# A change to a kernel

A Trainium2 kernel in Tile. Each change is traced through the code before it is run; then its result is given, and at the end why.

## The inputs

The reference program's inputs, by name, type and shape:

~~~text
x: float32 [64, 256, 256]
ctx_1024: float32 [64, 120, 256]
g_xattn: float32 [2]
g_ffn: float32 [2]
L0_xattn_Wq: float32 [1024, 256]
L0_xattn_Wk: float32 [1024, 256]
L0_xattn_Wv: float32 [1024, 256]
L0_xattn_Wo: float32 [256, 1024]
L0_xattn_bo: float32 [256]
L0_ffn_gate_w: float32 [256, 8]
L0_ffn_gate_b: float32 [8]
L0_ffn_expert_w: float32 [8, 256, 256]
L0_ffn_expert_b: float32 [8, 256]
L1_xattn_wq: float32 [256, 256]
L1_xattn_bq: float32 [256]
L1_xattn_wk: float32 [256, 256]
L1_xattn_bk: float32 [256]
L1_xattn_wv: float32 [256, 256]
L1_xattn_bv: float32 [256]
L1_xattn_wo: float32 [256, 256]
L1_xattn_bo: float32 [256]
L1_ffn_router_indices: int32 [512, 2]
L1_ffn_routing_weights: float32 [512, 8]
L1_ffn_gate_up_proj: float32 [8, 256, 512]
L1_ffn_gate_up_proj_bias: float32 [8, 512]
L1_ffn_down_proj: float32 [8, 256, 256]
L1_ffn_down_proj_bias: float32 [8, 256]
~~~

## The kernel

This version passes the check below.

~~~python
from contextlib import ExitStack
from itertools import product
import concourse.bass as bass
import concourse.tile as tile
from concourse import mybir
from concourse.masks import make_identity
from concourse._compat import with_exitstack
F32 = mybir.dt.float32
I32 = mybir.dt.int32
AF = mybir.ActivationFunctionType
ALU = mybir.AluOpType
AX = mybir.AxisListType
P = 128
D = 256
NQ = 256
NK = 120
NB = 2
NT = NB * NQ // P
TOK = NB * NQ
CTX = NB * NK
H0, D0 = 16, 64
H1, D1 = 16, 16
NC0 = H0 * D0 // P
NE = 8
VW = 2 * D1
EPS = 1e-5
THRESHOLD = 0.1
ALPHA = 1.702
LIMIT = 7.0
@with_exitstack
def kernel_body(
    ctx: ExitStack,
    tc: tile.TileContext,
    x,
    ctxT,
    g,
    wqT0,
    wkT0,
    wvT0,
    woT0,
    bo0,
    gate_w,
    gate_b,
    expert_w,
    expert_b,
    wq1,
    bq1,
    wk1,
    bk1,
    wv1,
    bv1,
    wo1,
    bo1,
    ridx,
    rw,
    gu_w,
    gu_b,
    dn_w,
    dn_b,
    out,
    n_groups,
):
    nc = tc.nc
    PSUM = bass.MemoryType.PSUM
    const = ctx.enter_context(tc.tile_pool(name="const", bufs=1))
    wp = ctx.enter_context(tc.tile_pool(name="weights", bufs=1))
    xp = ctx.enter_context(tc.tile_pool(name="x", bufs=3))
    cp = ctx.enter_context(tc.tile_pool(name="ctx", bufs=3))
    lnp = ctx.enter_context(tc.tile_pool(name="ln", bufs=2))
    xnp = ctx.enter_context(tc.tile_pool(name="xn", bufs=1))
    t4 = ctx.enter_context(tc.tile_pool(name="t4", bufs=4))
    qp = ctx.enter_context(tc.tile_pool(name="q", bufs=2))
    kp = ctx.enter_context(tc.tile_pool(name="k", bufs=2))
    vp = ctx.enter_context(tc.tile_pool(name="v", bufs=2))
    exp_f = ctx.enter_context(tc.tile_pool(name="exp_f", bufs=4))
    exp_b = ctx.enter_context(tc.tile_pool(name="exp_b", bufs=4))
    atp = ctx.enter_context(tc.tile_pool(name="attnT", bufs=8))
    aop = ctx.enter_context(tc.tile_pool(name="ao", bufs=1))
    bdp = ctx.enter_context(tc.tile_pool(name="bd", bufs=2))
    sm = ctx.enter_context(tc.tile_pool(name="small", bufs=4))
    ps_s = ctx.enter_context(tc.tile_pool(name="ps_s", bufs=2, space=PSUM))
    ps_m = ctx.enter_context(tc.tile_pool(name="ps_m", bufs=4, space=PSUM))
    def mm_psum():
        return ps_m.tile([P, 512], F32, tag="mm", name="mm")
    def t_psum():
        return ps_m.tile([P, 512], F32, tag="mm", name="tp")
    xv = x.rearrange("(b p c) d -> p b (c d)", p=P, c=NQ // P)
    ov = out.rearrange("(b p c) d -> p b (c d)", p=P, c=NQ // P)
    ctxv = ctxT.rearrange("(k p) n -> p k n", p=P)
    def load_group(gi):
        xt = xp.tile([P, NT, D], F32, tag="x", name="xt")
        nc.sync.dma_start(
            out=xt.rearrange("p (b c) d -> p b (c d)", b=NB),
            in_=xv[:, gi * NB : (gi + 1) * NB, :],
        )
        ct = cp.tile([P, 2, CTX], F32, tag="ct", name="ct")
        nc.sync.dma_start(out=ct, in_=ctxv[:, :, gi * CTX : (gi + 1) * CTX])
        return xt, ct
    first = load_group(0)
    def weight(ap, name, k):
        n = ap.shape[-1]
        t = wp.tile([P, k, n], F32, tag=name, name=name)
        nc.sync.dma_start(out=t, in_=ap.rearrange("(k p) n -> p k n", p=P))
        return t
    def rows(ap, name):
        n = ap.shape[-1]
        t = const.tile([P, n], F32, tag=name, name=name)
        nc.sync.dma_start(out=t, in_=ap.partition_broadcast(P))
        return t
    def plain(ap, name, dtype=F32):
        t = const.tile(list(ap.shape), dtype, tag=name, name=name)
        nc.sync.dma_start(out=t, in_=ap)
        return t
    ident = const.tile([P, P], F32, tag="ident", name="ident")
    make_identity(nc, ident)
    mhalf = const.tile([P, NT], F32, tag="mhalf", name="mhalf")
    nc.gpsimd.memset(mhalf, -0.5)
    wk0_s = weight(wkT0, "wk0", 2)
    wv0_s = weight(wvT0, "wv0", 2)
    wq0_s = weight(wqT0, "wq0", 2)
    g_s = rows(g, "g")
    bo0_s = rows(bo0, "bo0")
    wo0_s = weight(woT0, "wo0", NC0)
    gw_s = weight(gate_w, "gw", 2)
    gb_s = rows(gate_b, "gb")
    ew_s = wp.tile([P, 2, NE, D], F32, tag="ew", name="ew")
    for k in range(2):
        nc.sync.dma_start(
            out=ew_s[:, k], in_=expert_w[:, k * P : (k + 1) * P, :].rearrange("e p n -> p e n")
        )
    def padded(ap, name):
        t = const.tile([P, ap.shape[-1]], F32, tag=name, name=name)
        nc.gpsimd.memset(t, 0.0)
        nc.sync.dma_start(out=t[: ap.shape[0], :], in_=ap)
        return t
    eb_s = padded(expert_b, "eb")
    wT = const.tile([P, TOK], F32, tag="wT", name="wT")
    nc.gpsimd.memset(wT, 0.0)
    wq1_s = weight(wq1, "wq1", 2)
    wk1_s = weight(wk1, "wk1", 2)
    wv1_s = weight(wv1, "wv1", 2)
    wo1_s = weight(wo1, "wo1", 2)
    bq1_s = plain(bq1, "bq1")
    bk1_s = plain(bk1, "bk1")
    bv1_s = rows(bv1, "bv1")
    bo1_s = rows(bo1, "bo1")
    tg = const.tile([P, 4], F32, tag="tg", name="tg")
    nc.scalar.activation(tg, g_s, AF.Tanh)
    tg_x0, tg_x1, tg_f0, tg_f1 = (tg[:, i : i + 1] for i in range(4))
    nc.vector.tensor_scalar(bo0_s, bo0_s, tg_x0, None, ALU.mult)
    nc.vector.tensor_scalar(bo1_s, bo1_s, tg_x1, None, ALU.mult)
    hmask8 = const.tile([P, 8], F32, tag="hmask8", name="hmask8")
    nc.gpsimd.memset(hmask8, 1.0)
    nc.gpsimd.affine_select(
        out=hmask8, in_=hmask8, compare_op=ALU.is_ge, fill=0.0,
        base=0, pattern=[[-D1, 8]], channel_multiplier=1,
    )
    nc.gpsimd.affine_select(
        out=hmask8, in_=hmask8, compare_op=ALU.is_ge, fill=0.0,
        base=D1 - 1, pattern=[[D1, 8]], channel_multiplier=-1,
    )
    hmask = const.tile([P, 2], F32, tag="hmask", name="hmask")
    nc.gpsimd.tensor_tensor(hmask, hmask8[:, 0:2], hmask8[:, 2:4], ALU.add)
    nc.gpsimd.tensor_tensor(hmask, hmask, hmask8[:, 4:6], ALU.add)
    nc.gpsimd.tensor_tensor(hmask, hmask, hmask8[:, 6:8], ALU.add)
    vsp = []
    for i in range(2):
        t = const.tile([NK, NB, H1 // 2, 2 * VW], F32, tag=f"vsp{i}", name=f"vsp{i}")
        nc.gpsimd.memset(t, 0.0)
        vsp.append(t)
    def layernorm_T(xt):
        st = lnp.tile([P, NT, 6], F32, tag="st", name="st")
        mv = lnp.tile([P, NT, 2], F32, tag="mv", name="mv")
        for t in range(NT):
            nc.vector.bn_stats(out=st[:, t, :], in_=xt[:, t, :])
            nc.vector.bn_aggr(out=mv[:, t, :], in_=st[:, t, :])
        rstd = lnp.tile([P, NT], F32, tag="rstd", name="rstd")
        nc.gpsimd.tensor_scalar(rstd, mv[:, :, 1], EPS, None, ALU.add)
        nc.gpsimd.tensor_tensor(rstd, rstd, mhalf, ALU.pow)
        yield 0.5
        xn = xnp.tile([P, NT, D], F32, tag="xn", name="xn")
        for t in range(NT):
            nc.vector.tensor_scalar(
                xn[:, t, :], xt[:, t, :], mv[:, t, 0:1], rstd[:, t : t + 1],
                ALU.subtract, ALU.mult,
            )
        yield 0.5
        xnT = t4.tile([P, 2, TOK], F32, tag="t4", name="xnT")
        for k in range(2):
            tp = t_psum()
            for t in range(NT):
                nc.tensor.transpose(
                    tp[:, t * P : (t + 1) * P], xn[:, t, k * P : (k + 1) * P], ident
                )
            nc.scalar.copy(xnT[:, k, :], tp)
            yield 0.5
        return xnT
    def softmax(sp, scale, pool):
        sv = sp[:, :, : 4 * NK].rearrange("p j (c n) -> p j c n", n=NK)
        mx = sm.tile([P, 2, 4], F32, tag="mx", name="mx")
        nc.vector.tensor_reduce(mx, sv, AX.X, ALU.max)
        ex = pool.tile([P, 2, 4, NK], F32, tag="ex", name="ex")
        nc.vector.tensor_tensor(
            ex, sv, mx.unsqueeze(3).to_broadcast([P, 2, 4, NK]), ALU.subtract
        )
        nc.scalar.activation(ex, ex, AF.Exp, scale=scale)
        s = sm.tile([P, 2, 4], F32, tag="sum", name="sum")
        nc.vector.tensor_reduce(s, ex, AX.X, ALU.add)
        nc.vector.reciprocal(s, s)
        nc.gpsimd.tensor_tensor(
            ex, ex, s.unsqueeze(3).to_broadcast([P, 2, 4, NK]), ALU.mult
        )
        return ex
    def score_psum():
        return [ps_s.tile([P, 2, 512], F32, tag="sp", name="sp") for _ in range(2)]
    def transposed(blocks):
        tp = t_psum()
        for o, block in enumerate(blocks):
            nc.tensor.transpose(tp[:NK, o * P : (o + 1) * P], block, ident)
        aT = atp.tile([NK, 2, NQ], F32, tag="aT", name="aT")
        nc.scalar.copy(aT.rearrange("p j n -> p (j n)"), tp[:NK, :])
        return aT
    def project_out(xt, ts, aoT, w, n, gate):
        ps = mm_psum()
        for i in range(2):
            for c in range(n):
                nc.tensor.matmul(
                    ps[:, i * D : (i + 1) * D],
                    lhsT=aoT[:, c, i * P : (i + 1) * P],
                    rhs=w[:, c, :],
                    start=(c == 0),
                    stop=(c == n - 1),
                )
            if n > 2 and i == 0:
                yield 0.43 * n
        xs = xt[:, ts : ts + 2, :].rearrange("p t d -> p (t d)")
        nc.vector.scalar_tensor_tensor(xs, ps, gate, xs, ALU.mult, ALU.add)
        yield 0.43 * n
    def add_bias(xt, gated_bias):
        nc.gpsimd.tensor_tensor(
            xt, xt, gated_bias.unsqueeze(1).to_broadcast([P, NT, D]), ALU.add
        )
    def context0(ct):
        kT = kp.tile([P, NC0, CTX], F32, tag="kT", name="kT", bufs=1)
        for c2 in range(NC0 // 2):
            ps = mm_psum()
            for i in range(2):
                c = c2 * 2 + i
                for k in range(2):
                    nc.tensor.matmul(
                        ps[:, i * CTX : (i + 1) * CTX],
                        lhsT=wk0_s[:, k, c * P : (c + 1) * P],
                        rhs=ct[:, k, :],
                        start=(k == 0),
                        stop=(k == 1),
                    )
            nc.scalar.copy(
                kT[:, c2 * 2 : c2 * 2 + 2, :].rearrange("p c n -> p (c n)"), ps[:, : 2 * CTX]
            )
            yield 1.6
        vs = []
        for b in range(NB):
            v = vp.tile([NK, H0 * D0], F32, tag="v0", name="v0")
            for n in range(2):
                ps = mm_psum()
                for k in range(2):
                    nc.tensor.matmul(
                        ps[:NK, :],
                        lhsT=ct[:, k, b * NK : (b + 1) * NK],
                        rhs=wv0_s[:, k, n * 512 : (n + 1) * 512],
                        start=(k == 0),
                        stop=(k == 1),
                    )
                nc.scalar.copy(v[:, n * 512 : (n + 1) * 512], ps[:NK, :])
                yield 1.7
            vs.append(v)
        return kT, vs
    def attention0(xt, xnT, kT, vs):
        nch = NC0 // 2
        def queries(b, hf):
            qT = qp.tile([P, nch, NQ], F32, tag="qT", name="qT")
            for c2 in range(nch // 2):
                ps = mm_psum()
                for i in range(2):
                    c = hf * nch + c2 * 2 + i
                    for k in range(2):
                        nc.tensor.matmul(
                            ps[:, i * NQ : (i + 1) * NQ],
                            lhsT=wq0_s[:, k, c * P : (c + 1) * P],
                            rhs=xnT[:, k, b * NQ : (b + 1) * NQ],
                            start=(k == 0),
                            stop=(k == 1),
                        )
                nc.scalar.copy(
                    qT[:, c2 * 2 : c2 * 2 + 2, :].rearrange("p c n -> p (c n)"), ps
                )
                yield 1.7
            return qT
        def scores(b, hf, qT):
            sps = score_psum()
            for u in (1, 0):
                for i in range(2):
                    ci = u * 2 + i
                    for t, j in product(range(2), range(2)):
                        o = (t * 2 + i) * NK
                        r = slice(j * D0, (j + 1) * D0)
                        nc.tensor.matmul(
                            sps[u][:, j, o : o + NK],
                            lhsT=qT[r, ci, t * P : (t + 1) * P],
                            rhs=kT[r, hf * nch + ci, b * NK : (b + 1) * NK],
                            start=True,
                            stop=True,
                        )
            exs = {u: softmax(sps[u], D0**-0.5, exp_f) for u in (1, 0)}
            yield 1.8
            return exs
        def attend(b, hf, exs, aoT):
            aTs = {}
            for c in reversed(range(nch)):
                ex = exs[c // 2]
                aTs[c] = transposed(
                    [ex[:, j, t * 2 + c % 2, :] for j in range(2) for t in range(2)]
                )
                yield 0.45
            pss = [mm_psum() for _ in range(nch // 2)]
            for c in range(nch):
                for j in range(2):
                    h = 2 * (hf * nch + c) + j
                    nc.tensor.matmul(
                        pss[c // 2][j * D0 : (j + 1) * D0, c % 2 * NQ : (c % 2 + 1) * NQ],
                        lhsT=vs[b][:, h * D0 : (h + 1) * D0],
                        rhs=aTs[c][:, j, :],
                        start=True,
                        stop=True,
                    )
            for c2 in range(nch // 2):
                c = hf * nch + c2 * 2
                nc.scalar.copy(
                    aoT[:, c : c + 2, :], pss[c2].rearrange("p (i n) -> p i n", i=2)
                )
            yield 2.2
        def finish(b, hf, exs):
            yield from attend(b, hf, exs, aoT[b])
            if hf == 1:
                yield from project_out(xt, b * 2, aoT[b], wo0_s, NC0, tg_x0)
        add_bias(xt, bo0_s)
        aoT = {}
        before = None
        for b in range(NB):
            aoT[b] = aop.tile([P, NC0, NQ], F32, tag="ao0", name="ao0")
            for hf in range(2):
                qT = yield from queries(b, hf)
                exs = yield from scores(b, hf, qT)
                if before is not None:
                    yield from finish(*before)
                before = (b, hf, exs)
        yield from finish(*before)
    def add_weighted_bias(xt, w, bias):
        tp = t_psum()
        for t in range(NT):
            nc.tensor.transpose(tp[:NE, t * P : (t + 1) * P], w[:, t, :], ident)
        nc.scalar.copy(wT[:NE, :], tp[:NE, :])
        yield 0.5
        for tt in range(NT // 2):
            ps = mm_psum()
            for i in range(2):
                t = tt * 2 + i
                nc.tensor.matmul(
                    ps[:, i * D : (i + 1) * D],
                    lhsT=wT[:, t * P : (t + 1) * P],
                    rhs=bias,
                    start=True,
                    stop=True,
                )
            xs = xt[:, tt * 2 : tt * 2 + 2, :].rearrange("p t d -> p (t d)")
            nc.vector.tensor_tensor(xs, ps, xs, ALU.add)
            yield 0.9
    def ffn0(xt):
        xnT = yield from layernorm_T(xt)
        ps = mm_psum()
        for t in range(NT):
            for k in range(2):
                nc.tensor.matmul(
                    ps[:, t * NE : (t + 1) * NE],
                    lhsT=xnT[:, k, t * P : (t + 1) * P],
                    rhs=gw_s[:, k, :],
                    start=(k == 0),
                    stop=(k == 1),
                )
        full = [P, NT, NE]
        w = sm.tile(full, F32, tag="w", name="w")
        s = sm.tile([P, NT], F32, tag="ws", name="ws")
        z = sm.tile([P, NT], F32, tag="wz", name="wz")
        wide = s.unsqueeze(2).to_broadcast(full)
        nc.vector.tensor_tensor(
            w, ps[:, : NT * NE].rearrange("p (t e) -> p t e", t=NT),
            gb_s.unsqueeze(1).to_broadcast(full), ALU.add,
        )
        nc.vector.tensor_reduce(s, w, AX.X, ALU.max)
        nc.vector.tensor_tensor(w, w, wide, ALU.subtract)
        nc.scalar.activation(w, w, AF.Exp)
        yield 1.8
        nc.vector.tensor_reduce(s, w, AX.X, ALU.add)
        nc.vector.reciprocal(s, s)
        nc.vector.tensor_tensor(w, w, wide, ALU.mult)
        nc.vector.scalar_tensor_tensor(w, w, THRESHOLD, w, ALU.is_ge, ALU.mult)
        nc.vector.tensor_reduce(s, w, AX.X, ALU.add)
        nc.vector.tensor_scalar(z, s, 0.0, None, ALU.is_equal)
        nc.vector.tensor_tensor(s, s, z, ALU.add)
        nc.vector.reciprocal(s, s)
        nc.vector.tensor_tensor(w, w, wide, ALU.mult)
        nc.vector.tensor_scalar(w, w, tg_f0, None, ALU.mult)
        yield 1.0
        for t in range(NT):
            for e2 in range(NE // 2):
                ps = mm_psum()
                for k in range(2):
                    nc.tensor.matmul(
                        ps,
                        lhsT=xnT[:, k, t * P : (t + 1) * P],
                        rhs=ew_s[:, k, e2 * 2 : e2 * 2 + 2, :].rearrange("p e n -> p (e n)"),
                        start=(k == 0),
                        stop=(k == 1),
                    )
                for i in range(2):
                    e = e2 * 2 + i
                    nc.vector.scalar_tensor_tensor(
                        xt[:, t, :], ps[:, i * D : (i + 1) * D], w[:, t, e : e + 1],
                        xt[:, t, :], ALU.mult, ALU.add,
                    )
                yield 1.7
            if t == 0:
                yield from add_weighted_bias(xt, w, eb_s)
    def context1(ct, v):
        ps = mm_psum()
        for m in range(2):
            for k in range(2):
                nc.tensor.matmul(
                    ps[:, m * CTX : (m + 1) * CTX],
                    lhsT=wk1_s[:, k, m * P : (m + 1) * P],
                    rhs=ct[:, k, :],
                    start=(k == 0),
                    stop=(k == 1),
                )
        kT = kp.tile([P, 2, CTX], F32, tag="kT1", name="kT1", bufs=1)
        for m in range(2):
            nc.scalar.activation(
                kT[:, m, :], ps[:, m * CTX : (m + 1) * CTX], AF.Identity,
                bias=bk1_s[:, m : m + 1],
            )
        yield 1.6
        ps = mm_psum()
        for b in range(NB):
            for k in range(2):
                nc.tensor.matmul(
                    ps[:NK, b * D : (b + 1) * D],
                    lhsT=ct[:, k, b * NK : (b + 1) * NK],
                    rhs=wv1_s[:, k, :],
                    start=(k == 0),
                    stop=(k == 1),
                )
        pv = ps[:NK, :].rearrange("p (b r i d) -> p b r i d", b=NB, i=2, d=D1)
        bv = bv1_s[:NK, :].rearrange("p (r i d) -> p r i d", i=2, d=D1)
        for i in range(2):
            for b in range(NB):
                o = i * (VW + D1)
                nc.vector.tensor_tensor(
                    v[:, b, :, o : o + D1], pv[:, b, :, i, :], bv[:, :, i, :], ALU.add
                )
        yield 1.7
        return kT
    def attention1(xt, kT, v):
        xnT = yield from layernorm_T(xt)
        qT = t4.tile([P, 2, TOK], F32, tag="t4", name="qT1")
        for m in range(2):
            ps = mm_psum()
            for k in range(2):
                nc.tensor.matmul(
                    ps,
                    lhsT=wq1_s[:, k, m * P : (m + 1) * P],
                    rhs=xnT[:, k, :],
                    start=(k == 0),
                    stop=(k == 1),
                )
            nc.scalar.activation(qT[:, m, :], ps, AF.Identity, bias=bq1_s[:, m : m + 1])
            yield 1.7
        aoT = t4.tile([P, 2, TOK], F32, tag="t4", name="ao1")
        add_bias(xt, bo1_s)
        def scores(b, m):
            kbd = bdp.tile([P, 2, NK], F32, tag="kbd", name="kbd")
            nc.gpsimd.tensor_tensor(
                kbd,
                kT[:, m, b * NK : (b + 1) * NK].unsqueeze(1).to_broadcast([P, 2, NK]),
                hmask.unsqueeze(2).to_broadcast([P, 2, NK]),
                ALU.mult,
            )
            sps = score_psum()
            for t in range(2):
                o = b * NQ + t * P
                for r in range(4):
                    rows = slice(r * VW, (r + 1) * VW)
                    nc.tensor.matmul(
                        sps[r // 2][:, r % 2, t * 2 * NK : (t + 1) * 2 * NK],
                        lhsT=qT[rows, m, o : o + P],
                        rhs=kbd[rows].rearrange("p h n -> p (h n)"),
                        start=True,
                        stop=True,
                    )
            exs = [softmax(sp, D1**-0.5, exp_b) for sp in sps]
            yield 1.0
            return exs
        def attend(b, m, exs):
            aTs = []
            for r in range(4):
                ex = exs[r // 2]
                aTs.append(
                    transposed([ex[:, r % 2, t * 2 + i, :] for i in range(2) for t in range(2)])
                )
                yield 0.45
            ps = mm_psum()
            for i in range(2):
                for r in reversed(range(4)):
                    nc.tensor.matmul(
                        ps[r * VW : (r + 1) * VW, :NQ],
                        lhsT=v[:, b, m * 4 + r, i * VW : (i + 1) * VW],
                        rhs=aTs[r][:, i, :],
                        start=(i == 0),
                        stop=(i == 1),
                    )
            nc.scalar.copy(aoT[:, m, b * NQ : (b + 1) * NQ], ps[:, :NQ])
            yield 1.2
        def finish(b, m, exs):
            yield from attend(b, m, exs)
            if m == 1:
                yield from project_out(
                    xt, b * 2, aoT[:, :, b * NQ : (b + 1) * NQ], wo1_s, 2, tg_x1
                )
        before = None
        for b in range(NB):
            for m in range(2):
                exs = yield from scores(b, m)
                if before is not None:
                    yield from finish(*before)
                before = (b, m, exs)
        yield from finish(*before)
    def ffn1(xt):
        shape = [P, NT, NE]
        idx = sm.tile([P, NT, 2], I32, tag="idx", name="idx", bufs=1)
        rws = sm.tile(shape, F32, tag="rws", name="rws", bufs=1)
        for b in range(NB):
            tb = slice(b * NQ, (b + 1) * NQ)
            nc.sync.dma_start(
                out=idx[:, b * 2 : b * 2 + 2, :], in_=ridx[tb, :].rearrange("(p c) k -> p c k", p=P)
            )
            nc.sync.dma_start(
                out=rws[:, b * 2 : b * 2 + 2, :], in_=rw[tb, :].rearrange("(p c) e -> p c e", p=P)
            )
        gub_s = plain(gu_b, "gub")
        dnb_s = padded(dn_b, "dnb")
        lane_i = sm.tile([P, NE], I32, tag="lane_i", name="lane_i", bufs=1)
        nc.gpsimd.iota(lane_i, pattern=[[1, NE]], base=0, channel_multiplier=0)
        lane = sm.tile([P, NE], F32, tag="lane", name="lane", bufs=1)
        nc.vector.tensor_copy(lane, lane_i)
        idxf = sm.tile([P, NT, 2], F32, tag="idxf", name="idxf", bufs=1)
        nc.vector.tensor_copy(idxf, idx)
        w = sm.tile(shape, F32, tag="w1", name="w1", bufs=1)
        hit = sm.tile(shape, F32, tag="hit", name="hit", bufs=1)
        for k, o in enumerate((w, hit)):
            nc.vector.tensor_tensor(
                o, lane.unsqueeze(1).to_broadcast(shape),
                idxf[:, :, k : k + 1].to_broadcast(shape), ALU.is_equal,
            )
        nc.vector.tensor_tensor(w, w, hit, ALU.add)
        nc.vector.tensor_tensor(w, w, rws, ALU.mult)
        nc.vector.tensor_scalar(w, w, tg_f1, None, ALU.mult)
        xnT = yield from layernorm_T(xt)
        yield from add_weighted_bias(xt, w, dnb_s)
        for e in range(NE):
            gu = exp_b.tile([P, 2, 2, D], F32, tag="ex", name="gu")
            nc.sync.dma_start(out=gu, in_=gu_w[e].rearrange("(k p) s n -> p k s n", p=P))
            dn = cp.tile([P, 2, D], F32, tag="ct", name="dn")
            nc.sync.dma_start(out=dn, in_=dn_w[e].rearrange("(k p) n -> p k n", p=P))
            hT = t4.tile([P, 2, TOK], F32, tag="t4", name="hT")
            for m in range(2):
                pss = []
                for s in range(2):
                    ps = mm_psum()
                    for k in range(2):
                        nc.tensor.matmul(
                            ps,
                            lhsT=gu[:, k, s, m * P : (m + 1) * P],
                            rhs=xnT[:, k, :],
                            start=(k == 0),
                            stop=(k == 1),
                        )
                    pss.append(ps)
                gate = atp.tile([P, TOK], F32, tag="aT", name="gate")
                up = atp.tile([P, TOK], F32, tag="aT", name="up")
                sig = atp.tile([P, TOK], F32, tag="aT", name="sig")
                nc.vector.tensor_scalar(
                    gate, pss[0], gub_s[:, e, 0, m : m + 1], LIMIT, ALU.add, ALU.min
                )
                nc.vector.tensor_scalar(
                    up, pss[1], gub_s[:, e, 1, m : m + 1], LIMIT, ALU.add, ALU.min
                )
                nc.vector.tensor_scalar(up, up, -LIMIT, 1.0, ALU.max, ALU.add)
                nc.scalar.activation(sig, gate, AF.Sigmoid, scale=ALPHA)
                nc.vector.tensor_tensor(gate, gate, sig, ALU.mult)
                nc.vector.tensor_tensor(hT[:, m, :], up, gate, ALU.mult)
                yield 3.4
            for tt in range(NT // 2):
                ps = mm_psum()
                for i in range(2):
                    t = tt * 2 + i
                    for m in range(2):
                        nc.tensor.matmul(
                            ps[:, i * D : (i + 1) * D],
                            lhsT=hT[:, m, t * P : (t + 1) * P],
                            rhs=dn[:, m, :],
                            start=(m == 0),
                            stop=(m == 1),
                        )
                for i in range(2):
                    t = tt * 2 + i
                    nc.vector.scalar_tensor_tensor(
                        xt[:, t, :], ps[:, i * D : (i + 1) * D], w[:, t, e : e + 1],
                        xt[:, t, :], ALU.mult, ALU.add,
                    )
                yield 1.7
    def front(xt, ct):
        xnT = yield from layernorm_T(xt)
        kT, vs = yield from context0(ct)
        yield from attention0(xt, xnT, kT, vs)
    def back(gi, xt, ct):
        kT = yield from context1(ct, vsp[gi % 2])
        yield from ffn0(xt)
        yield from attention1(xt, kT, vsp[gi % 2])
        if gi == 0:
            yield from ffn1(xt)
        nc.sync.dma_start(
            out=ov[:, gi * NB : (gi + 1) * NB, :],
            in_=xt.rearrange("p (b c) d -> p b (c d)", b=NB),
        )
    def together(*stages):
        live = [[0.0, i, g, total] for i, (g, total) in enumerate(stages)]
        while live:
            s = min(live)
            try:
                s[0] += next(s[2]) / s[3]
            except StopIteration:
                live.remove(s)
    FRONT, BACK, FIRST = 66.0, 63.0, 105.0
    loaded = {0: first}
    for gi in range(n_groups + 1):
        stages = []
        if gi + 1 < n_groups:
            loaded[gi + 1] = load_group(gi + 1)
        if gi > 0:
            stages.append((back(gi - 1, *loaded.pop(gi - 1)), FIRST if gi == 1 else BACK))
        if gi < n_groups:
            stages.append((front(*loaded[gi]), FRONT))
        together(*stages)
def _laid_out(i):
    import numpy as np
    c = np.ascontiguousarray
    a = {k: np.asarray(v) for k, v in i.items()}
    def columns(v):
        return c(v.reshape(-1, P).T)
    gu = a["L1_ffn_gate_up_proj"]
    gub = a["L1_ffn_gate_up_proj_bias"]
    return {
        "x": c(a["x"].reshape(-1, D)),
        "ctxT": c(a["ctx_1024"].reshape(-1, D).T),
        "g": np.concatenate([a["g_xattn"], a["g_ffn"]]),
        "wqT0": c(a["L0_xattn_Wq"].T),
        "wkT0": c(a["L0_xattn_Wk"].T),
        "wvT0": c(a["L0_xattn_Wv"].T),
        "woT0": c(a["L0_xattn_Wo"].T),
        "bo0": c(a["L0_xattn_bo"]),
        "gate_w": c(a["L0_ffn_gate_w"]),
        "gate_b": c(a["L0_ffn_gate_b"]),
        "expert_w": c(a["L0_ffn_expert_w"]),
        "expert_b": c(a["L0_ffn_expert_b"]),
        "wq1": c(a["L1_xattn_wq"]),
        "bq1": columns(a["L1_xattn_bq"]),
        "wk1": c(a["L1_xattn_wk"]),
        "bk1": columns(a["L1_xattn_bk"]),
        "wv1": c(a["L1_xattn_wv"]),
        "bv1": c(a["L1_xattn_bv"]),
        "wo1": c(a["L1_xattn_wo"]),
        "bo1": c(a["L1_xattn_bo"]),
        "ridx": c(a["L1_ffn_router_indices"]),
        "rw": c(a["L1_ffn_routing_weights"]),
        "gu_w": c(gu.reshape(NE, D, D, 2).transpose(0, 1, 3, 2)),
        "gu_b": c(gub.reshape(NE, 2, P, 2).transpose(2, 0, 3, 1)),
        "dn_w": c(a["L1_ffn_down_proj"]),
        "dn_b": c(a["L1_ffn_down_proj_bias"]),
    }
def _program(arrays, n_tokens, n_groups):
    import concourse.bacc as bacc
    nc = bacc.Bacc("TRN2", target_bir_lowering=False, num_devices=1)
    args = [
        nc.dram_tensor(f"in_{k}", v.shape, mybir.dt.from_np(v.dtype), kind="ExternalInput").ap()
        for k, v in arrays.items()
    ]
    args.append(nc.dram_tensor("out_x", (n_tokens, D), F32, kind="ExternalOutput").ap())
    with tile.TileContext(nc) as tc:
        kernel_body(tc, *args, n_groups=n_groups)
    return nc
def kernel(**inputs):
    from concourse.bass_utils import run_bass_kernel_spmd
    arrays = _laid_out(inputs)
    n = arrays["x"].shape[0]
    nc = _program(arrays, n, n // TOK)
    r = run_bass_kernel_spmd(nc, [{f"in_{k}": v for k, v in arrays.items()}], core_ids=[0])
    return r.results[0]["out_x"].reshape(n // NQ, NQ, D)
~~~

## The check

Each version is built for the chip and then run in the instruction-level simulator with its race detector on. The run must end, and the outputs must be finite and agree with the reference within bounds. A version can fail by a data race, a semaphore race, a deadlock, NaN or inf, wrong values, a read of memory that it has not written, or a refusal by the build. The simulator fills memory that was never written with NaN and refuses most reads of bytes that still belong to an earlier tile. Tile gives a tile its slot at its first write; tiles of one tag take their slots in the order in which the code first writes them, while other ready work may be reordered; a deadlock over slots is found when the kernel is built.

## Change 1, to the kernel above

~~~diff
--- before.py
+++ after.py
@@ -23,6 +23,7 @@
 NC0 = H0 * D0 // P
 NE = 8
 VW = 2 * D1
+EW = 32
 EPS = 1e-5
 THRESHOLD = 0.1
 ALPHA = 1.702
@@ -64,8 +65,8 @@
     PSUM = bass.MemoryType.PSUM
     const = ctx.enter_context(tc.tile_pool(name="const", bufs=1))
     wp = ctx.enter_context(tc.tile_pool(name="weights", bufs=1))
-    xp = ctx.enter_context(tc.tile_pool(name="x", bufs=3))
-    cp = ctx.enter_context(tc.tile_pool(name="ctx", bufs=3))
+    xp = ctx.enter_context(tc.tile_pool(name="x", bufs=4))
+    cp = ctx.enter_context(tc.tile_pool(name="ctx", bufs=4))
     lnp = ctx.enter_context(tc.tile_pool(name="ln", bufs=2))
     xnp = ctx.enter_context(tc.tile_pool(name="xn", bufs=1))
     t4 = ctx.enter_context(tc.tile_pool(name="t4", bufs=4))
@@ -96,7 +97,9 @@
         ct = cp.tile([P, 2, CTX], F32, tag="ct", name="ct")
         nc.sync.dma_start(out=ct, in_=ctxv[:, :, gi * CTX : (gi + 1) * CTX])
         return xt, ct
-    first = load_group(0)
+    order = list(range(1, n_groups))
+    order.insert(max(len(order) - 2, 0), 0)
+    first = load_group(order[0])
     def weight(ap, name, k):
         n = ap.shape[-1]
         t = wp.tile([P, k, n], F32, tag=name, name=name)
@@ -121,21 +124,27 @@
     g_s = rows(g, "g")
     bo0_s = rows(bo0, "bo0")
     wo0_s = weight(woT0, "wo0", NC0)
-    gw_s = weight(gate_w, "gw", 2)
-    gb_s = rows(gate_b, "gb")
+    gw_s = wp.tile([P, 2, EW], F32, tag="gw", name="gw")
+    nc.gpsimd.memset(gw_s, 0.0)
+    nc.sync.dma_start(out=gw_s[:, :, :NE], in_=gate_w.rearrange("(k p) n -> p k n", p=P))
+    gb_s = const.tile([P, 1], F32, tag="gb", name="gb")
+    nc.gpsimd.memset(gb_s, 0.0)
+    for t in range(NT):
+        nc.sync.dma_start(out=gb_s[t * EW : t * EW + NE, :], in_=gate_b)
     ew_s = wp.tile([P, 2, NE, D], F32, tag="ew", name="ew")
     for k in range(2):
         nc.sync.dma_start(
             out=ew_s[:, k], in_=expert_w[:, k * P : (k + 1) * P, :].rearrange("e p n -> p e n")
         )
-    def padded(ap, name):
-        t = const.tile([P, ap.shape[-1]], F32, tag=name, name=name)
+    def strips(ap, name):
+        t = const.tile([P, 2, D], F32, tag=name, name=name)
         nc.gpsimd.memset(t, 0.0)
-        nc.sync.dma_start(out=t[: ap.shape[0], :], in_=ap)
-        return t
-    eb_s = padded(expert_b, "eb")
-    wT = const.tile([P, TOK], F32, tag="wT", name="wT")
-    nc.gpsimd.memset(wT, 0.0)
+        for i in range(NT):
+            nc.sync.dma_start(out=t[i * EW : i * EW + NE, i % 2, :], in_=ap)
+        return t.rearrange("p i d -> p (i d)")
+    eb_s = strips(expert_b, "eb")
+    w_s = const.tile([P, NT, EW], F32, tag="w_s", name="w_s")
+    nc.gpsimd.memset(w_s, 0.0)
     wq1_s = weight(wq1, "wq1", 2)
     wk1_s = weight(wk1, "wk1", 2)
     wv1_s = weight(wv1, "wv1", 2)
@@ -357,47 +366,43 @@
         yield from finish(*before)
     def add_weighted_bias(xt, w, bias):
         tp = t_psum()
-        for t in range(NT):
-            nc.tensor.transpose(tp[:NE, t * P : (t + 1) * P], w[:, t, :], ident)
-        nc.scalar.copy(wT[:NE, :], tp[:NE, :])
-        yield 0.5
-        for tt in range(NT // 2):
-            ps = mm_psum()
-            for i in range(2):
-                t = tt * 2 + i
-                nc.tensor.matmul(
-                    ps[:, i * D : (i + 1) * D],
-                    lhsT=wT[:, t * P : (t + 1) * P],
-                    rhs=bias,
-                    start=True,
-                    stop=True,
-                )
-            xs = xt[:, tt * 2 : tt * 2 + 2, :].rearrange("p t d -> p (t d)")
-            nc.vector.tensor_tensor(xs, ps, xs, ALU.add)
-            yield 0.9
+        nc.tensor.transpose(tp[:, :P], w.rearrange("p t e -> p (t e)"), ident)
+        wT = lnp.tile([P, P], F32, tag="wT", name="wT")
+        nc.scalar.copy(wT, tp[:, :P])
+        yield 0.2
+        pss = [mm_psum() for _ in range(2)]
+        for h in range(2):
+            r = slice(h * 2 * EW, (h + 1) * 2 * EW)
+            nc.tensor.matmul(pss[h], lhsT=wT[r, :], rhs=bias[r, :], start=True, stop=True)
+        for h in range(2):
+            xs = xt[:, h * 2 : h * 2 + 2, :].rearrange("p t d -> p (t d)")
+            nc.vector.tensor_tensor(xs, pss[h], xs, ALU.add)
+        yield 1.2
     def ffn0(xt):
         xnT = yield from layernorm_T(xt)
         ps = mm_psum()
-        for t in range(NT):
-            for k in range(2):
+        for k in range(2):
+            for t in range(NT):
                 nc.tensor.matmul(
-                    ps[:, t * NE : (t + 1) * NE],
-                    lhsT=xnT[:, k, t * P : (t + 1) * P],
-                    rhs=gw_s[:, k, :],
+                    ps[t * EW : (t + 1) * EW, :P],
+                    lhsT=gw_s[:, k, :],
+                    rhs=xnT[:, k, t * P : (t + 1) * P],
                     start=(k == 0),
                     stop=(k == 1),
                 )
+        lg = lnp.tile([P, P], F32, tag="lg", name="lg")
+        nc.scalar.activation(lg, ps[:, :P], AF.Identity, bias=gb_s)
+        yield 0.6
+        tp = t_psum()
+        nc.tensor.transpose(tp[:, :P], lg, ident)
+        logits = tp[:, :P].rearrange("p (t e) -> p t e", t=NT)[:, :, :NE]
         full = [P, NT, NE]
-        w = sm.tile(full, F32, tag="w", name="w")
+        w = w_s[:, :, :NE]
         s = sm.tile([P, NT], F32, tag="ws", name="ws")
         z = sm.tile([P, NT], F32, tag="wz", name="wz")
         wide = s.unsqueeze(2).to_broadcast(full)
-        nc.vector.tensor_tensor(
-            w, ps[:, : NT * NE].rearrange("p (t e) -> p t e", t=NT),
-            gb_s.unsqueeze(1).to_broadcast(full), ALU.add,
-        )
-        nc.vector.tensor_reduce(s, w, AX.X, ALU.max)
-        nc.vector.tensor_tensor(w, w, wide, ALU.subtract)
+        nc.vector.tensor_reduce(s, logits, AX.X, ALU.max)
+        nc.vector.tensor_tensor(w, logits, wide, ALU.subtract)
         nc.scalar.activation(w, w, AF.Exp)
         yield 1.8
         nc.vector.tensor_reduce(s, w, AX.X, ALU.add)
@@ -430,7 +435,7 @@
                     )
                 yield 1.7
             if t == 0:
-                yield from add_weighted_bias(xt, w, eb_s)
+                yield from add_weighted_bias(xt, w_s, eb_s)
     def context1(ct, v):
         ps = mm_psum()
         for m in range(2):
@@ -556,14 +561,16 @@
                 out=rws[:, b * 2 : b * 2 + 2, :], in_=rw[tb, :].rearrange("(p c) e -> p c e", p=P)
             )
         gub_s = plain(gu_b, "gub")
-        dnb_s = padded(dn_b, "dnb")
+        dnb_s = strips(dn_b, "dnb")
         lane_i = sm.tile([P, NE], I32, tag="lane_i", name="lane_i", bufs=1)
         nc.gpsimd.iota(lane_i, pattern=[[1, NE]], base=0, channel_multiplier=0)
         lane = sm.tile([P, NE], F32, tag="lane", name="lane", bufs=1)
         nc.vector.tensor_copy(lane, lane_i)
         idxf = sm.tile([P, NT, 2], F32, tag="idxf", name="idxf", bufs=1)
         nc.vector.tensor_copy(idxf, idx)
-        w = sm.tile(shape, F32, tag="w1", name="w1", bufs=1)
+        w_r = sm.tile([P, NT, EW], F32, tag="w1", name="w1", bufs=1)
+        nc.gpsimd.memset(w_r, 0.0)
+        w = w_r[:, :, :NE]
         hit = sm.tile(shape, F32, tag="hit", name="hit", bufs=1)
         for k, o in enumerate((w, hit)):
             nc.vector.tensor_tensor(
@@ -574,13 +581,13 @@
         nc.vector.tensor_tensor(w, w, rws, ALU.mult)
         nc.vector.tensor_scalar(w, w, tg_f1, None, ALU.mult)
         xnT = yield from layernorm_T(xt)
-        yield from add_weighted_bias(xt, w, dnb_s)
+        yield from add_weighted_bias(xt, w_r, dnb_s)
         for e in range(NE):
-            gu = exp_b.tile([P, 2, 2, D], F32, tag="ex", name="gu")
+            gu = exp_f.tile([P, 2, 2, D], F32, tag="ex", name="gu")
             nc.sync.dma_start(out=gu, in_=gu_w[e].rearrange("(k p) s n -> p k s n", p=P))
             dn = cp.tile([P, 2, D], F32, tag="ct", name="dn")
             nc.sync.dma_start(out=dn, in_=dn_w[e].rearrange("(k p) n -> p k n", p=P))
-            hT = t4.tile([P, 2, TOK], F32, tag="t4", name="hT")
+            hT = qp.tile([P, 2, TOK], F32, tag="qT", name="hT")
             for m in range(2):
                 pss = []
                 for s in range(2):
@@ -594,19 +601,21 @@
                             stop=(k == 1),
                         )
                     pss.append(ps)
-                gate = atp.tile([P, TOK], F32, tag="aT", name="gate")
-                up = atp.tile([P, TOK], F32, tag="aT", name="up")
+                glu = vp.tile([P, 2, TOK], F32, tag="v0", name="glu")
                 sig = atp.tile([P, TOK], F32, tag="aT", name="sig")
+                gate, up = glu[:, 0, :], glu[:, 1, :]
                 nc.vector.tensor_scalar(
                     gate, pss[0], gub_s[:, e, 0, m : m + 1], LIMIT, ALU.add, ALU.min
                 )
                 nc.vector.tensor_scalar(
                     up, pss[1], gub_s[:, e, 1, m : m + 1], LIMIT, ALU.add, ALU.min
                 )
-                nc.vector.tensor_scalar(up, up, -LIMIT, 1.0, ALU.max, ALU.add)
-                nc.scalar.activation(sig, gate, AF.Sigmoid, scale=ALPHA)
-                nc.vector.tensor_tensor(gate, gate, sig, ALU.mult)
-                nc.vector.tensor_tensor(hT[:, m, :], up, gate, ALU.mult)
+                nc.scalar.activation(sig, gate, AF.Exp, scale=-ALPHA)
+                nc.gpsimd.tensor_scalar(up, up, -LIMIT, 1.0, ALU.max, ALU.add)
+                nc.gpsimd.tensor_tensor(up, up, gate, ALU.mult)
+                nc.vector.tensor_scalar(sig, sig, 1.0, None, ALU.add)
+                nc.vector.reciprocal(sig, sig)
+                nc.vector.tensor_tensor(hT[:, m, :], up, sig, ALU.mult)
                 yield 3.4
             for tt in range(NT // 2):
                 ps = mm_psum()
@@ -627,38 +636,55 @@
                         xt[:, t, :], ALU.mult, ALU.add,
                     )
                 yield 1.7
-    def front(xt, ct):
-        xnT = yield from layernorm_T(xt)
-        kT, vs = yield from context0(ct)
+    def front(turn, xt, ct):
+        if turn == 0:
+            xnT = yield from layernorm_T(xt)
+            kT, vs = yield from context0(ct)
+        else:
+            kT, vs = yield from context0(ct)
+            xnT = yield from layernorm_T(xt)
         yield from attention0(xt, xnT, kT, vs)
-    def back(gi, xt, ct):
-        kT = yield from context1(ct, vsp[gi % 2])
-        yield from ffn0(xt)
-        yield from attention1(xt, kT, vsp[gi % 2])
-        if gi == 0:
-            yield from ffn1(xt)
+    def back(turn, gi, xt, ct):
+        kT = yield from context1(ct, vsp[turn % 2])
+        yield from attention1(xt, kT, vsp[turn % 2])
+        if gi != 0:
+            store(gi, xt)
+    def routed(gi, xt):
+        yield from ffn1(xt)
+        store(gi, xt)
+    def store(gi, xt):
         nc.sync.dma_start(
             out=ov[:, gi * NB : (gi + 1) * NB, :],
             in_=xt.rearrange("p (b c) d -> p b (c d)", b=NB),
         )
     def together(*stages):
-        live = [[0.0, i, g, total] for i, (g, total) in enumerate(stages)]
+        live = [[0.0, i, *stage] for i, stage in enumerate(stages)]
         while live:
             s = min(live)
             try:
                 s[0] += next(s[2]) / s[3]
+                if s[4] and s[0] >= 1.0:
+                    live.remove(s)
             except StopIteration:
                 live.remove(s)
-    FRONT, BACK, FIRST = 66.0, 63.0, 105.0
-    loaded = {0: first}
-    for gi in range(n_groups + 1):
+    FRONT, MIDDLE, BACK = 66.0, 33.0, 27.0
+    ROUTED = (28.0, 56.0)
+    loaded = [first]
+    for turn in range(n_groups + 2):
         stages = []
-        if gi + 1 < n_groups:
-            loaded[gi + 1] = load_group(gi + 1)
-        if gi > 0:
-            stages.append((back(gi - 1, *loaded.pop(gi - 1)), FIRST if gi == 1 else BACK))
-        if gi < n_groups:
-            stages.append((front(*loaded[gi]), FRONT))
+        if turn + 1 < n_groups:
+            loaded.append(load_group(order[turn + 1]))
+        if turn > 1:
+            stages.append((back(turn, order[turn - 2], *loaded[turn - 2]), BACK, False))
+        if 0 < turn <= n_groups:
+            stages.append((ffn0(loaded[turn - 1][0]), MIDDLE, False))
+        if turn < n_groups:
+            stages.append((front(turn, *loaded[turn]), FRONT, False))
+        if turn == n_groups:
+            rest = routed(0, loaded[order.index(0)][0])
+        if turn >= n_groups:
+            last = turn > n_groups
+            stages.append((rest, ROUTED[last], not last))
         together(*stages)
 def _laid_out(i):
     import numpy as np
~~~

### Trace

**Step 1. The hunks.**
1. `EW = 32`.
2. Pools `xp` (tag `x`) and `cp` (tag `ct`) go from 3 to 4 slots.
3. `order` moves group 0 to third from last; `first` loads `order[0]`.
4. `gw_s` becomes `[P, 2, 32]`, zeroed then loaded; `gb_s` becomes `[P, 1]`, loaded by four DMAs from `gate_b`; `strips` replaces `padded`; const `wT` goes; const `w_s` `[P, 4, 32]` comes.
5. `add_weighted_bias`: one transpose, `wT` in `lnp`, two K=64 matmuls into two `mm` tiles. `ffn0`: gate logits computed transposed, new `lg`, `w` becomes a view of `w_s`.
6. `ffn0` passes `w_s`.
7. `ffn1`: `strips(dn_b)`, padded `w_r`.
8. `gu` moves to `exp_f`, `hT` to `qp` tag `qT`.
9. `glu` in `vp` tag `v0`; sigmoid through Exp and reciprocal; two ops on GpSimd.
10. New stages `front`, `ffn0`, `back`, `routed`; `together` can pause a stage.
`_laid_out` is untouched.

**Step 2. The DMA into `gb_s`.** The line is `dma_start(out=gb_s[t * EW : t * EW + NE, :], in_=gate_b)`. The destination is `[8, 1]`: partitions 0-7, 32-39, 64-71, 96-103. `_laid_out` keeps `"gate_b": c(a["L0_ffn_gate_b"])` with no reshape. The passing code loads it through `rows`, with `n = ap.shape[-1]` and `partition_broadcast(P)`, the same route as the one-dimensional `g` from `np.concatenate`. It then broadcasts `gb_s.unsqueeze(1)` to `[P, NT, NE]`, so `gate_b` holds 8 values along its last dim, most plausibly as shape `(8,)`. Do the two sides agree? The counts do, 8 and 8; the shapes do not, `[8]` against `[8, 1]`. Every other load in the kernel has equal shapes on both sides: `plain` builds the tile from `ap.shape`, `weight` rearranges to three dims, and `columns` reshapes `bq1` and `bk1` on the host for per-partition use. This DMA alone has no such step. The lines of `dma_start` that compare shapes are not printed, so a refusal is possible here but not shown. If accepted, value e lands on partition `t*32+e`, which is what `lg` needs.

**Step 3. SBUF space, bytes per partition, after the change.**
- const: `ident` 512, `mhalf` 32, `g` 32, `bo0` 1024, `gb` 32, `eb` 2048, `w_s` 512, `bq1` 32, `bk1` 32, `bv1` 1024, `bo1` 1024, `tg` 32, masks 64, `vsp` 2×4096, `gub` 128, `dnb` 2048: 16768.
- weights: `wk0`, `wv0`, `wq0`, `wo0` 8192 each, `gw` 256, `ew` 16384, four of 2048: 57600.
- `x` 4×4096 = 16384; `ct` sized by `dn`, 4×2048 = 8192.
- ln, two slots each: 96+32+32+512+512 = 1184, doubled 2368. `xn` 4096. `t4` 16384.
- `q` 8192; `k` 7680+1920 = 9600; `v` 8192.
- `exp_f` now sized by `gu`, 4×4096 = 16384; `exp_b` 4×3840 = 15360; `attnT` 8×2048 = 16384; `ao` 8192; `bd` 1920.
- small: `mx`, `sum`, `ws`, `wz` 128 each, then 32+128+32+32+32+512+128: 1408.

Running sum: 16768, 74368, 90752, 98944, 101312, 105408, 121792, 129984, 139584, 147776, 164160, 179520, 195904, 204096, 206016, 207424. The Trainium skill, SBUF — State Buffer, gives about 208 KiB usable. Margin about 5,400 bytes, so it fits. PSUM stays at 4+4 banks.

**Step 4. Gate matmuls.** With k outer, k=0 issues four `start=True` matmuls into one bank, on partitions 0-31, 32-63, 64-95, 96-127. Does a later start clear an earlier group's bits? The Trainium skill, PSUM — Partial Sum Buffer, states that a start clears the bank only on the quadrants written and that groups in different quadrants are independent. M=32 gives one quadrant each, all from the full row tile. Columns 8-31 of `gw_s` are zero by memset, so all of `ps[:, :P]` is written. `lg` transposed puts token p on partition p and `t*32+e` on the free dim, matching `logits`. Each Vector op takes one PSUM input.

**Step 5. `add_weighted_bias`.** `wT` row `t*32+e` holds the weights of tile t. For h=0, rows 0-63: rows 0-7 meet the bias in half 0, rows 32-39 in half `1 % 2 = 1`. For h=1, rows 64-71 feed half 0 (tile 2) and 96-103 half 1 (tile 3). Padding is zero in both operands by the memsets. The two row tiles write separate `mm` tiles, hence separate banks. `w_s` is rewritten only by the next turn's `ffn0`, after this one is fully traced.

**Step 6. The activation.** `up*gate/(1+exp(-1.702*gate))` equals the old product. `gate` has no lower clamp, and Exp overflows only below about -52; values of that size are unlikely after layernorm, though the data is unseen. GpSimd touches only SBUF `glu`.

**Step 7. Schedule, n=8 as an example.** `order = [1,2,3,4,5,0,6,7]`. Group 0 runs `front` in turn 5, `ffn0` in 6, `back` in 7 = n-1, and `routed` starts in turn 8. Layer order per group holds. In a middle turn `x` has `loaded[turn-2 .. turn+1]` live, four in four slots; the last load, index 7, comes in turn 6, when index 3 was stored in turn 5. Group 0's tile stays live beside 6 and 7 without new loads. At turn 8 `ct` holds indices 6 and 7, leaving two slots for `dn`. `exp_f`, `qT` and `v0` are free of `front` from turn n on.

**Step 8. Shared tags.** `t4`: middle turn has `front` 1, `ffn0` 1, `back` xnT, qT, ao1. `back`'s xnT is released after the `qT` matmuls, and `ao1` is first written later, so the peak is four. Turn 8: `routed` xnT, `ffn0` xnT, two for `back`: four. Turn 9: three. `xn` has one slot and is held across yields, but its readers are transposes needing only `mm`, and no stage holds an `mm` tile across a yield except `project_out` in `front`. The copy into a new xnT can wait on `t4`; in turn 8 `routed` (0.5/28 per step) and `ffn0` write theirs beside `back`'s, three, then qT, four; `ao1` waits on `back`'s xnT, already read. `aT`: `front` holds 4, `back` 4, of 8. `st`, `mv`, `rstd`: two slots for three layernorms in turn 8; `mv` readers follow one yield later on Vector, and the third stage's `bn_aggr` is traced before them. Trace order at turn 8: `back` does `context1` first (1.6/27), `ffn0` and `routed` take both slots, and both do their `xn` step at 0.015 and 0.018, before `back` reaches layernorm at 0.12. No cycle arises. A paused `rest` stops at a yield with no `mm` held.

**Step 9. Forecast.** Values, PSUM groups, space and slots all close. The riskiest new accesses are the four-start bank in `ffn0`, closed by `ps[t * EW : (t + 1) * EW, :P]`, and the `gb_s` load, whose counts match but whose shapes differ. That load is traced early and would be met first, yet its refusal depends on unseen builder lines. On the printed lines the version is expected to pass, with refusal at that DMA as the main risk.

Verdict before the run: it passes the check (chance of passing: 57 in 100).

### Result

The version deadlocked.

~~~text
DeadlockException: Deadlock detected!
Tile dn_30867 (needed by I-30868, InstDMACopy from kernel.py::589) is waiting for a slot of tag 'ct' of pool 'ctx' (bufs=4); all of that tag's slots are held by ct_27363, ct_28329, dn_30391, dn_30632.
Tile gu_31073 (needed by I-31074, InstDMACopy from kernel.py::587) is waiting for a slot of tag 'ex' of pool 'exp_f' (bufs=4); all of that tag's slots are held by gu_30389, gu_30630, gu_30865, gu_30986.
Tile xn_30321 (needed by I-30322, InstTensorScalarPtr from kernel.py::192) is waiting for a slot of tag 'xn' (without tag= or offset=, a tile's tag is its name) of pool 'xn' (bufs=1); all of that tag's slots are held by xn_30316.
Tile kbd_30651 (needed by I-30652, InstTensorTensor from kernel.py::496) is waiting for a slot of tag 'kbd' (without tag= or offset=, a tile's tag is its name) of pool 'bd' (bufs=2); all of that tag's slots are held by kbd_30498, kbd_30528.
If the tiles on a line above must be live at the same time, raise bufs= for their tag or give some of them another tag.
  line 740, in kernel: nc = _program(arrays, n, n // TOK)
  line 733, in _program: with tile.TileContext(nc) as tc:
~~~

## Trying a fix

The message lists four slot waits; xn_30321 behind xn_30316 is the root. In turn `n_groups`, `ffn0` and the new `routed` stage both start in `layernorm_T`. Their steps of 0.5/33 and 0.5/28 alternate: `ffn0` writes xn_30316, `routed` writes xn_30321, `ffn0` traces its k=0 `tp`, `routed` its k=0 `tp`, then `ffn0` its k=1 `tp`. Tag `mm` keeps that order of first writes. The k=1 `tp` of `ffn0` waits behind a `tp` that reads xn_30321, which needs xn_30316 released, which needs that k=1 transpose. The `dn`, `gu` and `kbd` waits plausibly follow. Putting `routed` beside `ffn0` set it off. A repair must trace all readers of `xn` before another stage writes one. Removing the yields inside its life does this for every caller, without the 4096 bytes of a second slot.

~~~diff
--- before.py
+++ after.py
@@ -194,5 +194,4 @@
                 ALU.subtract, ALU.mult,
             )
-        yield 0.5
         xnT = t4.tile([P, 2, TOK], F32, tag="t4", name="xnT")
         for k in range(2):
@@ -203,5 +202,5 @@
                 )
             nc.scalar.copy(xnT[:, k, :], tp)
-            yield 0.5
+        yield 1.5
         return xnT
     def softmax(sp, scale, pool):
~~~

Each `xn` is now written and fully read in one step, so its release rests only on work traced before the next `xn`. The yields of `layernorm_T` still sum to 2.0, so later steps keep nearly their places. The step takes two of four `mm` slots, and at most one is held across a yield. `t4` still peaks at four, and no bytes are added. Values, which the deadlock may have hidden, remain the main risk. Chance of passing: 85 in 100.

The patched version passed the check.

The run confirms that the merged step clears the deadlock and that space and values hold in the check; the patched version was not run on a chip. The patch cures the fault and gives up only the other stages' trace turns inside that step. "A repair must trace all readers" is too strong: a second `xn` slot fits by step 3's total.

## Why change 1 failed

The deciding rule is the check's: tiles of one tag are first written in the order in which the code writes them. Every `tp` has tag `mm`, so free `mm` slots do not let a later `tp` pass an earlier one that waits.

The original kernel also had `bufs=1` for `xn` and the same yields. What protected it was timing: `front`'s last transposes were traced at 1.5/66 = 0.023, before `back` reached a layernorm at 3.3/105 = 0.031 or later.

On a chip. The build stops while the instructions are being ordered, so no program exists and nothing reaches a chip.

The trace in hindsight. Step 8 went wrong: "`xn` has one slot and is held across yields, but its readers are transposes needing only `mm`". It did not apply the first-write order within a tag. The same step computed that both stages "do their `xn` step at 0.015 and 0.018", used this only for `st`, `mv` and `rstd`, and concluded "No cycle arises." Carrying `together` three steps further would have shown the cycle. Step 9's claim that slots close is therefore false.

Step 8's remark that the third stage's `bn_aggr` "is traced before them" is false at that turn, where `back` reaches it at 0.12.

The `gb_s` load of step 2 was not refused: the patched version passed with it unchanged. The 207424-byte total recounts correctly.

To carry over. When a change makes interleaved stages use the same tags at once, write out the traced order step by step for every tag whose slots can all be held across a yield. Check whether a stage that waits for such a slot has work behind that wait that first-writes a tile of another shared tag, traced before the holder's last reader writes its own tile of that tag.
